# Edge pipeline of a GNN layer: four h2 slots, fewer per-step semaphore waits, and precomputed step values on ACT, DVE and PE

A Trainium2 kernel in raw Bass, reviewed for correctness before it was run.

## The reference

~~~python
import numpy as np
import jax
import jax.numpy as jnp
def _softmax(x, axis=-1):
    return jax.nn.softmax(x, axis=axis)
def _gelu(x):
    return jax.nn.gelu(x, approximate=True)
def _silu(x):
    return jax.nn.silu(x)
def _sigmoid(x):
    return jax.nn.sigmoid(x)
def _layernorm(x, axis=-1, eps=1e-05):
    m = jnp.mean(x, axis=axis, keepdims=True)
    v = jnp.var(x, axis=axis, keepdims=True)
    return (x - m) / jnp.sqrt(v + eps)
def _scatter_add(tgt, idx, src, axis=0):
    return tgt.at[idx].add(src)
def _segment_sum(src, seg, n):
    return jax.ops.segment_sum(src, seg, n)
kernel_name = 'mk_gnn_resnorm_d1_gnn_r8_3ff2d0'
def setup_inputs(seed: int=0):
    np.random.seed(seed)
    _w = jnp.asarray
    def _rec_inputs():
        import jax
        import jax.numpy as jnp
        _gk = jax.random.key(seed)
        x = -0.0003713 + 1 * jax.random.normal(jax.random.fold_in(_gk, 1), (6250, 128), jnp.float32)
        _s = jax.random.randint(jax.random.fold_in(_gk, 2), (50000,), 0, 6250, jnp.int32)
        _d = jax.random.randint(jax.random.fold_in(_gk, 3), (50000,), 0, 6250, jnp.int32)
        _loop = jnp.arange(6250, dtype=jnp.int32)
        src = jnp.concatenate([_s, _d, _loop])
        dst = jnp.concatenate([_d, _s, _loop])
        _o = jnp.argsort(dst, stable=True)
        src = src[_o]
        dst = dst[_o]
        edge_attr_5 = 0.000254407 + 0.99978 * jax.random.normal(jax.random.fold_in(_gk, 11), (106250, 5), jnp.float32)
        return (x, src, dst, edge_attr_5)
    x, src, dst, edge_attr_5 = _rec_inputs()
    def _L0_gnn_setup():
        import jax, jax.numpy as jnp
        import numpy as np
        N_NODES = 12500
        N_EDGES = 200000
        D_IN = 128
        D_MSG = 128
        D_HID = 128
        D_EDGE = 5
        D_CAT = D_IN + D_MSG
        D_U1, D_U2, D_OUT = (214, 172, 128)
        def _leaky(x):
            return jax.nn.leaky_relu(x, negative_slope=0.01)
        key = jax.random.key(seed)
        ks = jax.random.split(key, 12)
        def kaiming(k, shape):
            fan_in = shape[1]
            gain = np.sqrt(2.0 / (1.0 + 0.01 ** 2))
            return jax.random.normal(k, shape, dtype=jnp.float32) * (gain / np.sqrt(fan_in))
        x = jax.random.normal(ks[0], (N_NODES, D_IN), dtype=jnp.float32)
        edge_index = jax.random.randint(ks[1], (2, N_EDGES), 0, N_NODES, dtype=jnp.int64)
        edge_attr = jax.random.normal(ks[2], (N_EDGES, D_EDGE), dtype=jnp.float32)
        return {'x': x, 'edge_index': edge_index, 'edge_attr': edge_attr, 'Wm1': kaiming(ks[3], (D_HID, D_EDGE)), 'bm1': jnp.zeros((D_HID,), jnp.float32), 'Wm2': kaiming(ks[4], (D_HID, D_HID)), 'bm2': jnp.zeros((D_HID,), jnp.float32), 'Wm3': kaiming(ks[5], (D_MSG, D_HID)), 'bm3': jnp.zeros((D_MSG,), jnp.float32), 'ln_g': jnp.ones((D_CAT,), jnp.float32), 'ln_b': jnp.zeros((D_CAT,), jnp.float32), 'Wu1': kaiming(ks[6], (D_U1, D_CAT)), 'bu1': jnp.zeros((D_U1,), jnp.float32), 'Wu2': kaiming(ks[7], (D_U2, D_U1)), 'bu2': jnp.zeros((D_U2,), jnp.float32), 'Wu3': kaiming(ks[8], (D_OUT, D_U2)), 'bu3': jnp.zeros((D_OUT,), jnp.float32)}
    _L0_gnn_all = _L0_gnn_setup()
    _L0_gnn_in = {k: v for k, v in _L0_gnn_all.items() if k in ('Wm1', 'bm1', 'Wm2', 'bm2', 'Wm3', 'bm3', 'ln_g', 'ln_b', 'Wu1', 'bu1', 'Wu2', 'bu2', 'Wu3', 'bu3')}
    del _L0_gnn_all
    return {'x': x, 'src': src, 'dst': dst, 'edge_attr_5': edge_attr_5, 'L0_gnn_Wm1': _L0_gnn_in['Wm1'], 'L0_gnn_bm1': _L0_gnn_in['bm1'], 'L0_gnn_Wm2': _L0_gnn_in['Wm2'], 'L0_gnn_bm2': _L0_gnn_in['bm2'], 'L0_gnn_Wm3': _L0_gnn_in['Wm3'], 'L0_gnn_bm3': _L0_gnn_in['bm3'], 'L0_gnn_ln_g': _L0_gnn_in['ln_g'], 'L0_gnn_ln_b': _L0_gnn_in['ln_b'], 'L0_gnn_Wu1': _L0_gnn_in['Wu1'], 'L0_gnn_bu1': _L0_gnn_in['bu1'], 'L0_gnn_Wu2': _L0_gnn_in['Wu2'], 'L0_gnn_bu2': _L0_gnn_in['bu2'], 'L0_gnn_Wu3': _L0_gnn_in['Wu3'], 'L0_gnn_bu3': _L0_gnn_in['bu3']}
def reference(x, src, dst, edge_attr_5, L0_gnn_Wm1, L0_gnn_bm1, L0_gnn_Wm2, L0_gnn_bm2, L0_gnn_Wm3, L0_gnn_bm3, L0_gnn_ln_g, L0_gnn_ln_b, L0_gnn_Wu1, L0_gnn_bu1, L0_gnn_Wu2, L0_gnn_bu2, L0_gnn_Wu3, L0_gnn_bu3):
    import jax
    import jax.numpy as jnp
    def _L0_gnn_ref(x, edge_index, edge_attr, Wm1, bm1, Wm2, bm2, Wm3, bm3, ln_g, ln_b, Wu1, bu1, Wu2, bu2, Wu3, bu3):
        import jax, jax.numpy as jnp
        import numpy as np
        N_NODES = 12500
        N_EDGES = 200000
        D_IN = 128
        D_MSG = 128
        D_HID = 128
        D_EDGE = 5
        D_CAT = D_IN + D_MSG
        D_U1, D_U2, D_OUT = (214, 172, 128)
        def _leaky(x):
            return jax.nn.leaky_relu(x, negative_slope=0.01)
        h = _leaky(edge_attr @ Wm1.T + bm1)
        h = _leaky(h @ Wm2.T + bm2)
        msg = h @ Wm3.T + bm3
        dst = edge_index[1]
        aggr = jax.ops.segment_sum(msg, dst, num_segments=x.shape[0])
        cat = jnp.concatenate([x, aggr], axis=-1)
        mu = jnp.mean(cat, axis=-1, keepdims=True)
        var = jnp.mean((cat - mu) ** 2, axis=-1, keepdims=True)
        nrm = (cat - mu) * jax.lax.rsqrt(var + 1e-05) * ln_g + ln_b
        u = _leaky(nrm @ Wu1.T + bu1)
        u = _leaky(u @ Wu2.T + bu2)
        return u @ Wu3.T + bu3
    edge_index = jnp.stack([src, dst])
    x = _layernorm(x + _L0_gnn_ref(x, edge_index, edge_attr_5, L0_gnn_Wm1, L0_gnn_bm1, L0_gnn_Wm2, L0_gnn_bm2, L0_gnn_Wm3, L0_gnn_bm3, L0_gnn_ln_g, L0_gnn_ln_b, L0_gnn_Wu1, L0_gnn_bu1, L0_gnn_Wu2, L0_gnn_bu2, L0_gnn_Wu3, L0_gnn_bu3), axis=-1)
    return x
_drawn_inputs = setup_inputs
def setup_inputs(seed=0):
    import zlib
    import numpy as np
    out = dict(_drawn_inputs(seed))
    spreads = {'L0_gnn_bm1': (0.0, 0.1),
     'L0_gnn_bm2': (0.0, 0.1),
     'L0_gnn_bm3': (0.0, 0.1),
     'L0_gnn_ln_g': (1.0, 0.2),
     'L0_gnn_ln_b': (0.0, 0.1),
     'L0_gnn_bu1': (0.0, 0.1),
     'L0_gnn_bu2': (0.0, 0.1),
     'L0_gnn_bu3': (0.0, 0.1)}
    factors = {}
    for name, (base, spread) in spreads.items():
        noise = np.random.default_rng([zlib.crc32(name.encode()), seed]).standard_normal(out[name].shape)
        drawn = base * np.exp(spread * noise) if base else spread * noise
        out[name] = jnp.asarray(drawn.astype(out[name].dtype))
    for name, factor in factors.items():
        out[name] = (out[name] * factor).astype(out[name].dtype)
    return out
~~~

## The kernel before

This version passed the check below.

Parts that the change does not touch are left out, as marked.

~~~python
import concourse.bass as bass
from concourse import mybir
from contextlib import ExitStack
import numpy as np
F32 = mybir.dt.float32
F32R = mybir.dt.float32r
BF16 = mybir.dt.bfloat16
I32 = mybir.dt.int32
ALU = mybir.AluOpType
ACT = mybir.ActivationFunctionType
AX = mybir.AxisListType
NODES, EDGES, D, DE = 6250, 106250, 128, 5
U1, U2 = 214, 172
P = 128
GT = 4
GE = GT * P
PIECE = 8192
PIECES = -(-EDGES // PIECE)
EPAD = PIECES * PIECE
GROUPS = EPAD // GE
TILES = EPAD // P
R = DE + 1
K54 = 9 * R
PC = R * PIECE // P
CHUNK = 2048
CG = CHUNK // GE
BODY = 2 * CG
TURNS = GROUPS // BODY
PG = PIECE // GE
W = D + 1
WH = D + 2
WL = WH + D
WIN = 64
NT = -(-NODES // P)
LASTROWS = NODES - (NT - 1) * P
ST = 4
SUPERS = -(-NT // ST)
H1, H2 = U1 // 2, U2 // 2
NB = 7
SLOPE = 0.01
EPS = 1e-5
def gnn_kernel(nc, ea, dst_t, dst_g, x, wm1, wm1t, bm1, wm2t, bm2, wm3t, bm3, ln_g, ln_b,
               wu1t, bu1, wu2t, bu2, wu3t, bu3, out):
    ctx = ExitStack()
    with ctx:
        def sb(name, shape, dt=F32):
            return ctx.enter_context(nc.sbuf_tensor(name, shape, dt))
        def sem(name):
            return ctx.enter_context(nc.semaphore(name))
        parts_dram = nc.dram_tensor("parts_dram", [PIECES, K54, PIECE], BF16)
        wparts_dram = nc.dram_tensor("wparts_dram", [3 * R, 2 * D], BF16)
        meta_dram = nc.dram_tensor("meta_dram", [3, GROUPS], I32)
        ps = ctx.enter_context(nc.psum_tensor("ps", [P, 8, 512], F32))
        ident = sb("ident", [P, P])
        iota = sb("iota", [P, P])
        w1n = sb("w1n", [P, R])
        w1t = sb("w1t", [R, D])
        b2row = sb("b2row", [R, D])
        lin = sb("lin", [R, D])
        wres = sb("wres", [R, 2, D])
        wpart = sb("wpart", [R, 3, 2, D], BF16)
        w54 = sb("w54", [K54, 2, D], BF16)
        w2t = sb("w2t", [D, D])
        w3t = sb("w3t", [D, D])
        bm3b = sb("bm3b", [P, D])
        lng = sb("lng", [P, 2])
        lnb = sb("lnb", [P, 2])
        wu1 = sb("wu1", [P, 2, U1])
        wu2 = sb("wu2", [H1, 2, U2])
        wu3 = sb("wu3", [H2, 2, D])
        bu1c = sb("bu1c", [H1, 2])
        bu2c = sb("bu2c", [H2, 2])
        bu3b = sb("bu3b", [P, D])
        half = sb("half", [P, ST])
        eps = sb("eps", [P, ST])
        ea_sb = sb("ea_sb", [P, PC])
        zero_pc = sb("zero_pc", [P, PC])
        ea_part = sb("ea_part", [P, 3, PC], BF16)
        gmin = sb("gmin", [GROUPS // 2, 2], I32)
        gmax = sb("gmax", [GROUPS // 2, 2], I32)
        gpar = sb("gpar", [GROUPS // 2, 2], I32)
        ghalf = sb("ghalf", [GROUPS // 2, 2], I32)
        gmeta = sb("gmeta", [GROUPS // 2, 3, 2], I32)
        base_b = sb("base_b", [P, GROUPS], I32)
        meta_row = sb("meta_row", [1, 2 * GROUPS], I32)
        span_max = sb("span_max", [1, 1], I32)
        flag = sb("flag", [1, 1], I32)
        dst_sb = sb("dst_sb", [P, TILES], I32)
        dst_rel = sb("dst_rel", [P, TILES])
        a54 = sb("a54", [K54, 2, CHUNK], BF16)
        shared = sb("shared", [P, 4, 2, GE])
        h1, relu2, h2 = (shared[:, n, :, :] for n in range(3))
        h2_parts = sb("h2_parts", [P, 4, GT, WL], F32R)
        onehot = sb("onehot", [P, 2, GE], F32R)
        acc = sb("acc", [P, 2, NT, W])
        shift = sb("shift", [P, NT, W])
        x_sb = sb("x_sb", [P, NT, D])
        xb = sb("xb", [P, 2, ST, D])
        agg = sb("agg", [P, 2, ST, W])
        aggT = sb("aggT", [P, ST * P])
        msg = sb("msg", [P, 2, ST, D])
        bn = sb("bn", [P, ST, 12])
        mv = sb("mv", [P, ST, 2])
        rstd = sb("rstd", [P, 2, ST])
        mrs = sb("mrs", [P, 2, ST])
        nrm = sb("nrm", [P, 2, ST, 2 * D])
        nrmT = sb("nrmT", [P, 2, ST * P])
        z1, u1 = (shared[0:H1, n, :, :] for n in range(2))
        z2, u2 = (shared[0:H2, n, :, :] for n in range(2, 4))
        y = sb("y", [P, 2, ST, D])
        ybn = sb("ybn", [P, ST, 6])
        ymv = sb("ymv", [P, ST, 2])
        yrstd = sb("yrstd", [P, 2, ST])
        ymrs = sb("ymrs", [P, 2, ST])
        o_sb = sb("o_sb", [P, 2, ST, D])
        gdst = shift[0:GROUPS // 2, :, :].rearrange("p a b -> p (a b)")[:, 0:2 * GE].bitcast(I32)\
            .rearrange("p (a e) -> p a e", a=2)
        node_iota = shift[:, :, :].rearrange("p a b -> p (a b)")[:, 0:NT * P]
        weights_in = sem("weights_in")
        late_in = sem("late_in")
        b2row_zero = sem("b2row_zero")
        b2row_in = sem("b2row_in")
        x_zero = sem("x_zero")
        ea_in = sem("ea_in")
        dst_in = sem("dst_in")
        consts = sem("consts")
        pool_ident = sem("pool_ident")
        lin_mm = sem("lin_mm")
        wsplit = sem("wsplit")
        w54_in = sem("w54_in")
# ... lines 131 to 142 left out
        s1_done = sem("s1_done")
        h1_ready = sem("h1_ready")
        s2_done = sem("s2_done")
        relu2_ready = sem("relu2_ready")
        h2_ready = sem("h2_ready")
        hi_ready = sem("hi_ready")
        lo_ready = sem("lo_ready")
        acc_hi_done = sem("acc_hi_done")
        onehot_ready = sem("onehot_ready")
        s3_done = sem("s3_done")
        acc_done = sem("acc_done")
        g_tile_in = sem("g_tile_in")
        g_iota = sem("g_iota")
# ... lines 156 to 194 left out
        N_WEIGHTS, N_LATE = 5, 14
# ... lines 196 to 210 left out
        def _(sp):
# ... lines 212 to 250 left out
            with sp.If(general < 1):
                def load_chunk(q, k, free):
                    if free:
                        sp.wait_ge(s2_done, q * PG + CG * (k - 1))
                    sp.dma_start(a54[:, k % 2, :], parts_dram[bass.ds(q, 1), :, k * CHUNK:(k + 1) * CHUNK]
                                 .rearrange("q r n -> (q r) n")).then_inc(chunk_in[k % 2], 16)
                def feed(q, first, store, load):
                    sp.wait_ge(parts_out, 48 * (q + 1))
                    load_chunk(q, 0, not first)
                    load_chunk(q, 1, not first)
                    load_chunk(q, 2, True)
                    if store:
# ... lines 263 to 287 left out
                        sp.wait_ge(g_s2_done, q * (PIECE // P) + k + 1)
                        sp.dma_start(a54[:, 0, 0:P], parts_dram[bass.ds(q, 1), :, bass.ds(k * P, P)]
                                     .rearrange("q r n -> (q r) n")).then_inc(g_tile_in, 16)
            sp.wait_ge(edges_done, 1)
            for n, (a, b) in enumerate([(0, 2 * ST), (2 * ST, NT)]):
                lo = max(a, 1)
                sp.dma_start(shift[0:WIN, lo:b, :], acc[WIN:P, 1, lo - 1:b - 1, :]).then_inc(shift_in[n], 16)
                sp.dma_start(shift[WIN:P, a:b, :], acc[0:WIN, 1, a:b, :]).then_inc(shift_in[n], 16)
            for s in range(SUPERS):
                t0 = s * ST * P
                sp.wait_ge(out_ready, s + 1)
                if s < SUPERS - 1:
                    sp.dma_start(out[t0:t0 + ST * P, :].rearrange("(t p) f -> p t f", p=P), o_sb[:, s % 2, :, :])\
                        .then_inc(out_stored[s % 2], 16)
                else:
                    sp.dma_start(out[t0:NODES, :], o_sb[0:LASTROWS, s % 2, 0, :]).then_inc(out_stored[s % 2], 16)
            sp.wait_ge(out_stored[0], 16 * ((SUPERS + 1) // 2))
            sp.wait_ge(out_stored[1], 16 * (SUPERS // 2))
        @block.scalar
        def _(act):
            act.dma_start(w1n[:, 0:DE], wm1).then_inc(weights_in, 16)
            act.dma_start(w1n[:, DE:R], bm1.rearrange("(p a) -> p a", a=1)).then_inc(weights_in, 16)
            act.dma_start(w1t[0:DE, :], wm1t).then_inc(weights_in, 16)
            act.dma_start(w1t[DE:R, :], bm1.rearrange("(a p) -> a p", a=1)).then_inc(weights_in, 16)
            act.dma_start(w2t[:, :], wm2t).then_inc(weights_in, 16)
            act.wait_ge(b2row_zero, 1)
            act.dma_start(b2row[DE:R, :], bm2.rearrange("(a p) -> a p", a=1)).then_inc(b2row_in, 16)
            act.wait_ge(wsplit, 6)
            act.dma_start(wparts_dram.ap().rearrange("(k r) n -> r k n", r=R),
                          wpart[:, :, :, :].rearrange("r k h n -> r k (h n)")).then_inc(wparts_out, 16)
            act.wait_ge(wparts_out, 16)
            act.dma_start(w54[:, :, :].rearrange("k h n -> k (h n)"),
                          wparts_dram.ap().partition_broadcast(3)).then_inc(w54_in, 16)
            act.wait_ge(flag_ready, 1)
            general = act.value_load(flag[0:1, 0:1], min_val=0, max_val=1)
            with act.If(general < 1):
                def first_relu(g, j, peeled):
                    act.wait_ge(s1_done, g + 1)
                    if not (peeled and g < 2):
                        act.wait_ge(s2_done, g - 1)
                    act.activation(h1[:, j % 2, :], ps[:, j % 2, :], ACT.Relu, scale=1.0 - SLOPE).then_inc(h1_ready, 1)
                def second_relu(g, j, peeled):
                    act.wait_ge(s2_done, g + 1)
                    if not (peeled and g < 2):
                        act.wait_ge(h2_ready, g - 1)
                    act.activation(relu2[:, j % 2, :], ps[:, 2 + j % 2, :], ACT.Relu, scale=1.0 - SLOPE)\
                        .then_inc(relu2_ready, 1)
                def high_part(g, j, peeled):
                    act.wait_ge(h2_ready, g + 1)
                    if not (peeled and g < 4):
                        act.wait_ge(s3_done, g - 3)
                    act.activation(h2_parts[:, j % 4, :, 0:D], h2[:, j % 2, :].rearrange("p (t f) -> p t f", t=GT),
                                   ACT.Copy).then_inc(hi_ready, 1)
                def act_edge_step(s, j, peeled, last=False):
                    if not (peeled and s < 2) and not (last and s - 2 >= GROUPS):
                        second_relu(s - 2, (j - 2) % BODY, peeled)
                    if not (peeled and s < 3):
                        high_part(s - 3, (j - 3) % BODY, peeled)
                    if not last:
                        first_relu(s, j, peeled)
                for j in range(BODY):
                    act_edge_step(j, j, True)
                with act.Fori(1, TURNS) as i:
                    for j in range(BODY):
                        act_edge_step(i * BODY + j, j, False)
                for j in range(3):
                    act_edge_step(GROUPS + j, j, True, True)
            with act.Else():
                with act.Fori(0, TILES) as t:
                    act.wait_ge(g_s1_done, t + 1)
                    act.activation(h1[:, 0, 0:P], ps[:, 0, 0:P], ACT.Relu, scale=1.0 - SLOPE).then_inc(g_h1_ready, 1)
                    act.wait_ge(g_s2_done, t + 2)
                    act.activation(relu2[:, 0, 0:P], ps[:, 1, 0:P], ACT.Relu, scale=1.0 - SLOPE).then_inc(g_relu2_ready, 1)
                    act.wait_ge(g_h2_ready, t + 1)
                    act.activation(h2_parts[:, 0, 0, 0:D], h2[:, 0, 0:P], ACT.Copy).then_inc(g_hi_ready, 1)
            act.wait_ge(late_in, 16 * N_LATE)
            def copy_aggT(s, q, static):
                nt = tiles_of(s, q, static)
                act.wait_ge(a1_done, s + q + 1)
                if static is None or static + q >= 1:
                    act.wait_ge(a2_done, s + q)
                act.activation(aggT[:, 0:nt * P], ps[:, 0, 0:nt * P], ACT.Copy).then_inc(aggT_ready, 1)
            def scale_nrmT(s, static):
                n = tiles_of(s, 0, static) * P
                if static is None or static >= 1:
                    act.wait_ge(u1_done, 2 * s)
                for h in range(2):
                    act.wait_ge(t_done, 2 * s + h + 1)
                    act.activation(nrmT[:, h, 0:n], ps[:, 1 + h, 0:n], ACT.Identity,
                                   bias=lnb[:, h:h + 1], scale=lng[:, h:h + 1]).then_inc(nrmT_ready, 1)
            def add_bias(s, static, done, read, z, bank, bias, rows, ready):
                n = tiles_of(s, 0, static) * P
                for h in range(2):
# ... lines 381 to 427 left out
        def _(pool):
            pool.memset(b2row[:, :], 0.0).then_inc(b2row_zero, 1)
            pool.iota(iota[:, :], pattern=[[1, P]], base=0, channel_multiplier=0,
                      allow_small_or_imprecise_dtypes=True).then_inc(consts, 1)
            pool.memset(zero_pc[:, :], 0.0).then_inc(split_step, 1)
            def split_quarter(q, n, first):
                pool.wait_ge(split_step, 3 * q + n + 1)
                if n == 0:
                    pool.wait_ge(ea_in, 16 * (q + 1))
                    if not first:
                        pool.wait_ge(parts_out, 48 * q)
                    pool.tensor_tensor(ea_part[:, 0, :], ea_sb[:, :], zero_pc[:, :], ALU.add).then_inc(split_step, 1)
                elif n == 1:
                    pool.tensor_tensor(ea_sb[:, :], ea_sb[:, :], ea_part[:, 0, :], ALU.subtract).then_inc(split_step, 1)
                elif n == 2:
                    pool.tensor_tensor(ea_part[:, 1, :], ea_sb[:, :], zero_pc[:, :], ALU.add).then_inc(split_step, 1)
                else:
                    pool.tensor_tensor(ea_part[:, 2, :], ea_sb[:, :], ea_part[:, 1, :], ALU.subtract).then_inc(parts_ready, 1)
            def split_piece(q, first):
                for n in range(4):
                    split_quarter(q, n, first)
            split_piece(0, True)
            pool.memset(h2_parts[:, :, :, D:D + 1].bitcast(F32), 1.0).then_inc(ones_ready, 1)
            pool.memset(h2_parts[:, :, :, D + 1:WH].bitcast(F32), 0.0).then_inc(ones_ready, 1)
            pool.memset(x_sb[:, NT - 1, :], 0.0).then_inc(x_zero, 1)
            pool.memset(ident[:, :], 0.0).then_inc(pool_ident, 1)
            pool.wait_ge(pool_ident, 1)
            pool.affine_select(out=ident[:, :], in_=ident[:, :], compare_op=ALU.not_equal, fill=1.0,
                               base=0, pattern=[[-1, P]], channel_multiplier=1).then_inc(pool_ident, 1)
            pool.memset(half[:, :], -0.5).then_inc(consts, 1)
            pool.memset(eps[:, :], EPS).then_inc(consts, 1)
            pool.memset(acc[:, 1, :, :], 0.0).then_inc(acc_zero, 1)
            pool.memset(acc[:, 0, NT // 2:NT, :], 0.0).then_inc(acc_zero, 1)
            pool.wait_ge(flag_ready, 1)
            general = pool.value_load(flag[0:1, 0:1], min_val=0, max_val=1)
            with pool.If(general < 1):
                def low_part(g, j):
                    pool.wait_ge(hi_ready, g + 1)
                    pool.tensor_tensor(h2_parts[:, j % 4, :, WH:WL], h2[:, j % 2, :].rearrange("p (t f) -> p t f", t=GT),
                                       h2_parts[:, j % 4, :, 0:D].bitcast(F32), ALU.subtract).then_inc(lo_ready, 1)
                def piece_turn(q, split):
                    for j in range(PG):
                        if split and j % 2 == 0 and j < 8:
                            split_quarter(q + 1, j // 2, False)
                        low_part(q * PG + j, j)
                piece_turn(0, True)
                with pool.Fori(1, PIECES - 1) as q:
                    piece_turn(q, True)
                piece_turn(PIECES - 1, False)
            with pool.Else():
                pool.iota(node_iota, pattern=[[1, NT * P]], base=0, channel_multiplier=0,
                          allow_small_or_imprecise_dtypes=True).then_inc(g_iota, 1)
                with pool.Fori(1, PIECES) as q:
                    split_piece(q, False)
                with pool.Fori(0, TILES) as t:
                    pool.wait_ge(g_hi_ready, t + 1)
                    pool.tensor_tensor(h2_parts[:, 0, 0, WH:WL], h2[:, 0, 0:P], h2_parts[:, 0, 0, 0:D].bitcast(F32),
                                       ALU.subtract).then_inc(g_lo_ready, 1)
            pool.wait_ge(late_in, 16 * N_LATE)
            pool.wait_ge(consts, 3)
            def add_bu3(s, par, static):
                nt = tiles_of(s, 0, static)
                if static is None or static >= 2:
                    pool.wait_ge(y_ready, s - 1)
                pool.tensor_tensor(xb[:, par, 0:nt, :], x_sb[:, bass.ds(from_tile(s, 0), nt), :],
                                   bu3b[:, :].unsqueeze(1).to_broadcast([P, nt, D]), ALU.add).then_inc(xb_ready, 1)
            def scales(n, nt, b, ready, step, used, used_per, used_from, mv_, r, m, done):
                pool.wait_ge(ready, n + 1)
                if used_from:
                    pool.wait_ge(used, (n - 1) * used_per)
                pool.tensor_tensor(r[:, b, 0:nt], mv_[:, 0:nt, 1], eps[:, 0:nt], ALU.add).then_inc(step, 1)
                pool.tensor_scalar(m[:, b, 0:nt], mv_[:, 0:nt, 0], -1.0, None, ALU.mult).then_inc(step, 1)
                pool.wait_ge(step, 3 * n + 2)
                pool.tensor_tensor(r[:, b, 0:nt], r[:, b, 0:nt], half[:, 0:nt], ALU.pow).then_inc(step, 1)
                pool.wait_ge(step, 3 * n + 3)
                pool.tensor_tensor(m[:, b, 0:nt], m[:, b, 0:nt], r[:, b, 0:nt], ALU.mult).then_inc(done, 1)
            def pool_step(s, par, has, static):
# ... lines 505 to 514 left out
        def _(dve):
# ... lines 516 to 521 left out
            dve.tensor_scalar(ghalf[:, :], gmin[:, :], 7, None, ALU.logical_shift_right).then_inc(meta_step, 1)
            dve.wait_ge(meta_step, 4)
            dve.tensor_tensor(gmeta[:, 2, :], gmax[:, :], gmeta[:, 0, :], ALU.subtract).then_inc(meta_step, 1)
            dve.scalar_tensor_tensor(out=gmeta[:, 1, :], in0=gpar[:, :], scalar=float(NT), in1=ghalf[:, :],
                                     op0=ALU.mult, op1=ALU.add).then_inc(meta_step, 1)
            dve.wait_ge(lin_mm, 1)
            dve.wait_ge(b2row_in, 16)
            dve.scalar_tensor_tensor(out=wres[:, 1, :], in0=ps[0:R, 7, 0:D], scalar=SLOPE, in1=b2row[:, :],
                                     op0=ALU.mult, op1=ALU.add)
            dve.tensor_copy(wres[:, 0, :], w1t[:, :]).then_inc(wsplit, 1)
            dve.wait_ge(wsplit, 1)
            for part in range(3):
                dve.tensor_copy(wpart[:, part, :, :], wres[:, :, :]).then_inc(wsplit, 1)
                if part < 2:
                    dve.wait_ge(wsplit, 2 + 2 * part)
                    dve.tensor_tensor(wres[:, :, :], wres[:, :, :], wpart[:, part, :, :], ALU.subtract).then_inc(wsplit, 1)
                    dve.wait_ge(wsplit, 3 + 2 * part)
            dve.memset(acc[:, 0, 0:NT // 2, :], 0.0).then_inc(acc_zero, 1)
            dve.wait_ge(meta_in, 32)
            dve.tensor_reduce(span_max[:, :], meta_row[:, GROUPS:2 * GROUPS], AX.X, ALU.max).then_inc(meta_step, 1)
            dve.wait_ge(meta_step, 7)
            dve.tensor_scalar(flag[:, :], span_max[:, :], float(P), None, ALU.is_ge).then_inc(flag_ready, 1)
            dve.tensor_tensor(dst_rel[:, :].rearrange("p (g t) -> p g t", t=GT),
                              dst_sb[:, :].rearrange("p (g t) -> p g t", t=GT),
                              base_b[:, :].unsqueeze(2).to_broadcast([P, GROUPS, GT]),
                              ALU.subtract).then_inc(rel_ready, 1)
            dve.wait_ge(acc_zero, 3)
            dve.wait_ge(rel_ready, 1)
            dve.wait_ge(consts, 1)
            dve.wait_ge(flag_ready, 1)
            general = dve.value_load(flag[0:1, 0:1], min_val=0, max_val=1)
            def leaky(out_, in_):
                return dve.scalar_tensor_tensor(out=out_, in0=in_, scalar=SLOPE, in1=in_, op0=ALU.mult, op1=ALU.max)
            def leaky_sum(out_, z, relu):
                return dve.scalar_tensor_tensor(out=out_, in0=z, scalar=SLOPE, in1=relu, op0=ALU.mult, op1=ALU.add)
            with dve.If(general < 1):
                def second_leaky(g, j, peeled):
                    dve.wait_ge(relu2_ready, g + 1)
                    if not (peeled and g < 2):
                        dve.wait_ge(lo_ready, g - 1)
                    leaky_sum(h2[:, j % 2, :], ps[:, 2 + j % 2, :], relu2[:, j % 2, :]).then_inc(h2_ready, 1)
                def make_onehot(g, j, peeled):
                    if not (peeled and g < 2):
                        dve.wait_ge(s3_done, g - 1)
                    dve.tensor_tensor(onehot[:, j % 2, :].rearrange("p (t n) -> p t n", n=P),
                                      iota[:, :].unsqueeze(1).to_broadcast([P, GT, P]),
                                      dst_rel[:, bass.ds(g * GT, GT)].unsqueeze(2).to_broadcast([P, GT, P]),
                                      ALU.is_equal).then_inc(onehot_ready, 1)
                def window(g):
                    slot = dve.value_load(meta_row[0:1, bass.ds(g, 1)], min_val=0, max_val=2 * NT - 1)
                    return acc[:, :, :, :].rearrange("p a b c -> p (a b) c")[:, bass.ds(slot, 1), :]\
                        .rearrange("p a c -> p (a c)")
                def add_high(g, j, peeled, dst):
                    dve.wait_ge(s3_done, g + 1)
                    if not (peeled and g < 1):
                        dve.wait_ge(acc_done, g)
                    dve.tensor_tensor(dst, ps[:, 4 + j % 4, 0:W], dst, ALU.add).then_inc(acc_hi_done, 1)
                def add_low(g, j, dst):
                    dve.wait_ge(acc_hi_done, g + 1)
                    dst = dst[:, 0:D]
                    dve.tensor_tensor(dst, ps[:, 4 + j % 4, WH:WL], dst, ALU.add).then_inc(acc_done, 1)
                LAG = 6
                def dve_edge_step(s, j, peeled, last=False):
                    adds = not (peeled and s < LAG)
                    if adds:
                        dst = window(s - LAG)
                        add_high(s - LAG, (j - LAG) % BODY, peeled, dst)
                    if not (peeled and s < 1) and not (last and s - 1 >= GROUPS):
                        second_leaky(s - 1, (j - 1) % BODY, peeled)
                    if adds:
                        add_low(s - LAG, (j - LAG) % BODY, dst)
                    if not (peeled and s < 3) and not (last and s - 3 >= GROUPS):
                        make_onehot(s - 3, (j - 3) % BODY, peeled)
                for j in range(BODY):
                    dve_edge_step(j, j, True)
                with dve.Fori(1, TURNS) as i:
                    for j in range(BODY):
                        dve_edge_step(i * BODY + j, j, False)
                for j in range(LAG):
                    dve_edge_step(GROUPS + j, j, True, True)
                dve.wait_ge(acc_done, GROUPS)
            with dve.Else():
                dve.wait_ge(g_iota, 1)
                with dve.Fori(0, TILES) as t:
                    dve.wait_ge(g_relu2_ready, t + 1)
                    leaky_sum(h2[:, 0, 0:P], ps[:, 1, 0:P], relu2[:, 0, 0:P]).then_inc(g_h2_ready, 1)
                    for w in range(NB):
                        n = t * NB + w
                        dve.tensor_scalar(onehot[:, :, :].rearrange("p a b -> p (a b)")[:, 0:NB * P],
                                          node_iota[:, w * NB * P:(w + 1) * NB * P],
                                          dst_sb[:, bass.ds(t, 1)], None, ALU.is_equal).then_inc(g_onehot, 1)
                        dve.wait_ge(g_s3_done, n + 1)
                        for bank, (a, b) in enumerate([(0, 3), (3, 6), (6, NB)]):
                            dst = acc[:, 0, w * NB + a:w * NB + b, :]
                            last = dve.tensor_tensor(
                                dst, ps[:, 2 + bank, 0:(b - a) * WH].rearrange("p (a c) -> p a c", c=WH)[:, :, 0:W],
                                dst, ALU.add)
                        last.then_inc(g_acc_done, 1)
                        dve.wait_ge(g_acc_done, n + 1)
            dve.memset(shift[0:WIN, 0, :], 0.0).then_inc(edges_done, 1)
            dve.wait_ge(late_in, 16 * N_LATE)
            dve.wait_ge(shift_in[0], 32)
            dve.wait_ge(edges_done, 1)
            def gather(s, q, par, static):
                nt = tiles_of(s, q, static)
                t0 = from_tile(s, q)
                b = 1 - par
                if static is not None and static + q == 2:
                    dve.wait_ge(shift_in[1], 32)
                if static is None or static + q >= 2:
                    dve.wait_ge(a1_done, s + q - 1)
# ... lines 633 to 663 left out
            def mlp_leaky(s, static, z_ready, read, read_per, u, z, ready):
                n = tiles_of(s, 0, static) * P
                for h in range(2):
                    if h == 0 and (static is None or static >= 1):
                        dve.wait_ge(read, read_per * s)
                    dve.wait_ge(z_ready, 2 * s + h + 1)
# ... lines 670 to 683 left out
                    last = dve.bn_stats(ybn[:, t, :], y[:, b, t, :])
                last.then_inc(ybn_ready, 1)
            def y_moments(s, q, par, static):
                nt = tiles_of(s, q, static)
                for t in range(nt):
                    last = dve.bn_aggr(ymv[:, t, :], ybn[:, t, :])
                last.then_inc(ystats_ready, 1)
            def dve_step(s, par, has, static):
                if has(-1):
                    residual(s, -1, par, static)
                    dve.wait_ge(ybn_ready, s)
                if has(2):
                    x_stats(s, 2, static)
                if has(-1):
                    y_moments(s, -1, par, static)
                if has(0):
                    mlp_leaky(s, static, z1_ready, u2_done, 2, u1, z1, u1_ready)
                if has(2):
                    messages(s, 2, par, static)
                    dve.wait_ge(bn_ready, s + 3)
                if has(3):
                    gather(s, 3, par, static)
                if has(2):
                    moments(s, 2, par, static)
                if has(0):
                    mlp_leaky(s, static, z2_ready, u3_done, 1, u2, z2, u2_ready)
            node_steps(dve, dve_step, -3, SUPERS)
        @block.tensor
        def _(pe):
            pe.wait_ge(weights_in, 16 * N_WEIGHTS)
            pe.matmul(ps[0:R, 7, 0:D], w1n[:, :], w2t[:, :], start=True, stop=True).then_inc(lin_mm, 1)
            pe.wait_ge(w54_in, 16)
            pe.wait_ge(flag_ready, 1)
            general = pe.value_load(flag[0:1, 0:1], min_val=0, max_val=1)
            with pe.If(general < 1):
                def layer1(g, j, turn, peeled):
                    if j % CG == 0:
                        pe.wait_ge(chunk_in[j // CG], 16 * (turn + 1))
                    if not (peeled and g < 2):
                        pe.wait_ge(h1_ready, g - 1)
                    e0 = (j % CG) * GE
                    pe.matmul(ps[:, j % 2, :], w54[:, 0, :], a54[:, j // CG, e0:e0 + GE],
                              start=True, stop=True).then_inc(s1_done, 1)
                def layer2(g, j, peeled):
                    pe.wait_ge(h1_ready, g + 1)
                    if not (peeled and g < 2):
                        pe.wait_ge(h2_ready, g - 1)
                    for t in range(GT):
                        pe.matmul(ps[:, 2 + j % 2, t * P:(t + 1) * P], h1[:, j % 2, t * P:(t + 1) * P],
                                  w2t[:, :], start=t == 0, stop=False, skip_group_check=True)
                    for t in range(GT):
                        e0 = (j % CG) * GE + t * P
                        last = pe.matmul(ps[:, 2 + j % 2, t * P:(t + 1) * P], a54[:, j // CG, e0:e0 + P],
                                         w54[:, 1, :], start=False, stop=True, skip_group_check=True)
                    last.then_inc(s2_done, 1)
                def edge_sum(g, j, peeled):
                    pe.wait_ge(lo_ready, g + 1)
                    pe.wait_ge(onehot_ready, g + 1)
                    if not (peeled and g < 4):
                        pe.wait_ge(acc_done, g - 3)
                    for t in range(GT):
                        last = pe.matmul(ps[:, 4 + j % 4, 0:WL], onehot[:, j % 2, t * P:(t + 1) * P],
                                         h2_parts[:, j % 4, t, :], start=t == 0, stop=t == GT - 1)
                    last.then_inc(s3_done, 1)
                LAG = 5
                def pe_edge_step(s, j, turn, peeled, last=False):
                    if not (peeled and s < 2) and not (last and s - 2 >= GROUPS):
                        layer2(s - 2, (j - 2) % BODY, peeled)
                    if not last:
                        layer1(s, j, turn, peeled)
                    if not (peeled and s < LAG):
                        edge_sum(s - LAG, (j - LAG) % BODY, peeled)
                pe.wait_ge(ones_ready, 2)
                for j in range(BODY):
                    pe_edge_step(j, j, 0, True)
                with pe.Fori(1, TURNS) as i:
                    for j in range(BODY):
                        pe_edge_step(i * BODY + j, j, i, False)
                for j in range(LAG):
                    pe_edge_step(GROUPS + j, j, None, True, True)
            with pe.Else():
                pe.wait_ge(ones_ready, 2)
                pe.sem_inc(g_s2_done, 1)
                with pe.Fori(0, TILES) as t:
                    pe.wait_ge(g_tile_in, 16 * (t + 1))
                    pe.matmul(ps[:, 0, 0:P], w54[:, 0, :], a54[:, 0, 0:P], start=True, stop=True).then_inc(g_s1_done, 1)
                    pe.wait_ge(g_h1_ready, t + 1)
                    pe.matmul(ps[:, 1, 0:P], a54[:, 0, 0:P], w54[:, 1, :], start=True, stop=False)
                    pe.matmul(ps[:, 1, 0:P], h1[:, 0, 0:P], w2t[:, :], start=False, stop=True).then_inc(g_s2_done, 1)
                    pe.wait_ge(g_lo_ready, t + 1)
                    for w in range(NB):
                        pe.wait_ge(g_onehot, t * NB + w + 1)
                        for k in range(NB):
                            c0 = (k % 3) * WH
                            hot = onehot[:, k * P // GE, k * P % GE:k * P % GE + P]
                            pe.matmul(ps[:, 2 + k // 3, c0:c0 + WH], hot, h2_parts[:, 0, 0, 0:WH], start=True, stop=False)
                            last = pe.matmul(ps[:, 2 + k // 3, c0:c0 + D], hot, h2_parts[:, 0, 0, WH:WL],
                                             start=False, stop=True)
                        last.then_inc(g_s3_done, 1)
            pe.wait_ge(pool_ident, 2)
            pe.wait_ge(late_in, 16 * N_LATE)
            def transpose_agg(s, q, par, static):
                nt = tiles_of(s, q, static)
                pe.wait_ge(agg_ready, s + q + 1)
                if static is None or static + q >= 1:
# ... lines 789 to 819 left out
            def last_layer(s, q, static):
# ... lines 821 to 823 left out
                for k in range(2):
                    pe.wait_ge(u2_ready, 2 * (s + q) + k + 1)
                    for t in range(nt):
                        last = pe.matmul(ps[:, 7, t * P:(t + 1) * P], u2[:, k, t * P:(t + 1) * P], wu3[:, k, :],
                                         start=k == 0 and t == 0, stop=k == 1, skip_group_check=True)
                last.then_inc(u3_done, 1)
            def pe_step(s, par, has, static):
# ... lines 831 to 843 left out
def kernel(x, src, dst, edge_attr_5, L0_gnn_Wm1, L0_gnn_bm1, L0_gnn_Wm2, L0_gnn_bm2, L0_gnn_Wm3, L0_gnn_bm3,
# ... lines 845 to 869 left out
    args = [nc.dram_tensor(f"in_{k}", a.shape, mybir.dt.from_np(a.dtype), kind="ExternalInput").ap()
            for k, a in arrays.items()]
    out = nc.dram_tensor("out", (NODES, D), F32, kind="ExternalOutput").ap()
# ... lines 873 to 876 left out
~~~

## The change

The edge loop spends sequencer time on waits that other waits already imply, because each engine runs its stages in a fixed staggered order. The change widens `h2` from two to four slots by using the fourth plane of `shared`, which is idle during the edge phase. It then drops the buffer-reuse waits in `first_relu`, `second_relu`, `high_part`, `second_leaky`, `make_onehot`, `layer1`, `layer2` and `edge_sum`. It also evaluates the commonly used step expressions once per step with `compute_val`, so that the remaining waits and slices can share them.

~~~diff
--- before.py
+++ after.py
@@ -88,9 +88,10 @@
         dst_sb = sb("dst_sb", [P, TILES], I32)
         dst_rel = sb("dst_rel", [P, TILES])
         a54 = sb("a54", [K54, 2, CHUNK], BF16)
         shared = sb("shared", [P, 4, 2, GE])
-        h1, relu2, h2 = (shared[:, n, :, :] for n in range(3))
+        h1, relu2 = (shared[:, n, :, :] for n in range(2))
+        h2 = shared[:, 2:4, :, :].rearrange("p a b e -> p (a b) e")
         h2_parts = sb("h2_parts", [P, 4, GT, WL], F32R)
         onehot = sb("onehot", [P, 2, GE], F32R)
         acc = sb("acc", [P, 2, NT, W])
         shift = sb("shift", [P, NT, W])
@@ -322,24 +323,21 @@
             general = act.value_load(flag[0:1, 0:1], min_val=0, max_val=1)
             with act.If(general < 1):
                 def first_relu(g, j, peeled):
                     act.wait_ge(s1_done, g + 1)
-                    if not (peeled and g < 2):
-                        act.wait_ge(s2_done, g - 1)
                     act.activation(h1[:, j % 2, :], ps[:, j % 2, :], ACT.Relu, scale=1.0 - SLOPE).then_inc(h1_ready, 1)
                 def second_relu(g, j, peeled):
                     act.wait_ge(s2_done, g + 1)
-                    if not (peeled and g < 2):
-                        act.wait_ge(h2_ready, g - 1)
                     act.activation(relu2[:, j % 2, :], ps[:, 2 + j % 2, :], ACT.Relu, scale=1.0 - SLOPE)\
                         .then_inc(relu2_ready, 1)
                 def high_part(g, j, peeled):
                     act.wait_ge(h2_ready, g + 1)
-                    if not (peeled and g < 4):
-                        act.wait_ge(s3_done, g - 3)
-                    act.activation(h2_parts[:, j % 4, :, 0:D], h2[:, j % 2, :].rearrange("p (t f) -> p t f", t=GT),
+                    act.activation(h2_parts[:, j % 4, :, 0:D], h2[:, j % 4, :].rearrange("p (t f) -> p t f", t=GT),
                                    ACT.Copy).then_inc(hi_ready, 1)
                 def act_edge_step(s, j, peeled, last=False):
+                    if not peeled:
+                        for value in (s - 1, s - 2, s + 1):
+                            act.compute_val(value)
                     if not (peeled and s < 2) and not (last and s - 2 >= GROUPS):
                         second_relu(s - 2, (j - 2) % BODY, peeled)
                     if not (peeled and s < 3):
                         high_part(s - 3, (j - 3) % BODY, peeled)
@@ -462,9 +460,9 @@
             general = pool.value_load(flag[0:1, 0:1], min_val=0, max_val=1)
             with pool.If(general < 1):
                 def low_part(g, j):
                     pool.wait_ge(hi_ready, g + 1)
-                    pool.tensor_tensor(h2_parts[:, j % 4, :, WH:WL], h2[:, j % 2, :].rearrange("p (t f) -> p t f", t=GT),
+                    pool.tensor_tensor(h2_parts[:, j % 4, :, WH:WL], h2[:, j % 4, :].rearrange("p (t f) -> p t f", t=GT),
                                        h2_parts[:, j % 4, :, 0:D].bitcast(F32), ALU.subtract).then_inc(lo_ready, 1)
                 def piece_turn(q, split):
                     for j in range(PG):
                         if split and j % 2 == 0 and j < 8:
@@ -556,14 +554,10 @@
                 return dve.scalar_tensor_tensor(out=out_, in0=z, scalar=SLOPE, in1=relu, op0=ALU.mult, op1=ALU.add)
             with dve.If(general < 1):
                 def second_leaky(g, j, peeled):
                     dve.wait_ge(relu2_ready, g + 1)
-                    if not (peeled and g < 2):
-                        dve.wait_ge(lo_ready, g - 1)
-                    leaky_sum(h2[:, j % 2, :], ps[:, 2 + j % 2, :], relu2[:, j % 2, :]).then_inc(h2_ready, 1)
-                def make_onehot(g, j, peeled):
-                    if not (peeled and g < 2):
-                        dve.wait_ge(s3_done, g - 1)
+                    leaky_sum(h2[:, j % 4, :], ps[:, 2 + j % 2, :], relu2[:, j % 2, :]).then_inc(h2_ready, 1)
+                def make_onehot(g, j):
                     dve.tensor_tensor(onehot[:, j % 2, :].rearrange("p (t n) -> p t n", n=P),
                                       iota[:, :].unsqueeze(1).to_broadcast([P, GT, P]),
                                       dst_rel[:, bass.ds(g * GT, GT)].unsqueeze(2).to_broadcast([P, GT, P]),
                                       ALU.is_equal).then_inc(onehot_ready, 1)
@@ -582,17 +576,20 @@
                     dve.tensor_tensor(dst, ps[:, 4 + j % 4, WH:WL], dst, ALU.add).then_inc(acc_done, 1)
                 LAG = 6
                 def dve_edge_step(s, j, peeled, last=False):
                     adds = not (peeled and s < LAG)
+                    if not peeled:
+                        for value in (s, s - LAG, s - LAG + 1):
+                            dve.compute_val(value)
                     if adds:
                         dst = window(s - LAG)
                         add_high(s - LAG, (j - LAG) % BODY, peeled, dst)
                     if not (peeled and s < 1) and not (last and s - 1 >= GROUPS):
                         second_leaky(s - 1, (j - 1) % BODY, peeled)
                     if adds:
                         add_low(s - LAG, (j - LAG) % BODY, dst)
                     if not (peeled and s < 3) and not (last and s - 3 >= GROUPS):
-                        make_onehot(s - 3, (j - 3) % BODY, peeled)
+                        make_onehot(s - 3, (j - 3) % BODY)
                 for j in range(BODY):
                     dve_edge_step(j, j, True)
                 with dve.Fori(1, TURNS) as i:
                     for j in range(BODY):
@@ -718,17 +715,13 @@
             with pe.If(general < 1):
                 def layer1(g, j, turn, peeled):
                     if j % CG == 0:
                         pe.wait_ge(chunk_in[j // CG], 16 * (turn + 1))
-                    if not (peeled and g < 2):
-                        pe.wait_ge(h1_ready, g - 1)
                     e0 = (j % CG) * GE
                     pe.matmul(ps[:, j % 2, :], w54[:, 0, :], a54[:, j // CG, e0:e0 + GE],
                               start=True, stop=True).then_inc(s1_done, 1)
                 def layer2(g, j, peeled):
                     pe.wait_ge(h1_ready, g + 1)
-                    if not (peeled and g < 2):
-                        pe.wait_ge(h2_ready, g - 1)
                     for t in range(GT):
                         pe.matmul(ps[:, 2 + j % 2, t * P:(t + 1) * P], h1[:, j % 2, t * P:(t + 1) * P],
                                   w2t[:, :], start=t == 0, stop=False, skip_group_check=True)
                     for t in range(GT):
@@ -738,16 +731,17 @@
                     last.then_inc(s2_done, 1)
                 def edge_sum(g, j, peeled):
                     pe.wait_ge(lo_ready, g + 1)
                     pe.wait_ge(onehot_ready, g + 1)
-                    if not (peeled and g < 4):
-                        pe.wait_ge(acc_done, g - 3)
                     for t in range(GT):
                         last = pe.matmul(ps[:, 4 + j % 4, 0:WL], onehot[:, j % 2, t * P:(t + 1) * P],
                                          h2_parts[:, j % 4, t, :], start=t == 0, stop=t == GT - 1)
                     last.then_inc(s3_done, 1)
                 LAG = 5
                 def pe_edge_step(s, j, turn, peeled, last=False):
+                    if not peeled:
+                        for value in (s - 1, s - 4):
+                            pe.compute_val(value)
                     if not (peeled and s < 2) and not (last and s - 2 >= GROUPS):
                         layer2(s - 2, (j - 2) % BODY, peeled)
                     if not last:
                         layer1(s, j, turn, peeled)
~~~

## The check

The check is the build for the chip, then a run in the instruction-level simulator with its race detector on. The run must end, and the outputs must be finite and agree with the reference within bounds. The ways it can end:

A. it passes
B. a data race: two accesses to the same memory (SBUF, PSUM or DRAM) that nothing orders, a PSUM bank conflict among them
C. a semaphore race: a wait that different increments can meet, or an increment or clear that is not ordered with a wait and can change what the wait sees
D. deadlock or hang: instructions wait on each other for ever, whether the build finds the cycle, the simulator stops, or the run times out
E. NaN or inf turns up in an output or on the way
F. wrong values: finite, but they differ from the reference by more than the check allows
G. a read of memory that was never written or still holds another tile's data, or an access out of bounds
H. the build refuses the kernel: no space, an operand or instruction that the hardware rules do not allow, or a check of the builder such as low-precision accumulation
I. the chip stops the program with an error

## The review, before the run

Program order per step s:
- ACT: `second_relu(s-2)`, `high_part(s-3)`, `first_relu(s)`.
- PE: `layer2(s-2)`, `layer1(s)`, `edge_sum(s-5)`.
- DVE: `add_high(s-6)`, `second_leaky(s-1)`, `add_low(s-6)`, `make_onehot(s-3)`.

BODY = 8, PIECES = 13, GROUPS = 208, TURNS = 26. Each deleted wait must follow from a remaining one, in the fill and drain steps as well as in the loop.

**Implied everywhere**
- `first_relu(g)` overwrites `h1[g%2]`. `second_relu(g-2)`, just before it on ACT, waits for s2_done >= g-1. Safe.
- `second_relu(g)` overwrites `relu2[g%2]`. `high_part(g-2)`, one ACT step earlier, waits for h2_ready >= g-1. Safe.
- `high_part(g)` overwrites `h2_parts[g%4]`. `second_relu(g+1)` has waited for `layer2(g+1)`, which PE runs after `edge_sum(g-4)`. At g=207 that wait is absent, but the earlier s2_done >= 208 covers `edge_sum(203)`. Safe.
- `second_leaky(g)` overwrites `h2[g%4]`. relu2_ready >= g+1 implies `layer2(g)`, which follows `edge_sum(g-4)`, which waited for `low_part(g-4)`. `high_part(g-4)` precedes `second_relu(g)` on ACT. Safe.
- `layer1(g)` overwrites bank g%2. `layer2(g-2)`, just before it, waits for h1_ready >= g-1. Safe.
- `edge_sum(g)` overwrites bank 4+g%4. onehot_ready >= g+1 comes from DVE step g+3, after `add_low(g-4)`. Safe.
- The new `h2` slots share memory with `u2`, but DVE writes `u2` only after `dve.wait_ge(acc_done, GROUPS)`. The merge "p (a b) e" is contiguous, and `h2[:, 0, 0:P]` keeps its place in the general path.

**layer2, the least trusted place**

`layer2(g)` overwrites PSUM bank 2+g%2, which `second_leaky(g-2)` reads on DVE. The deleted line was `pe.wait_ge(h2_ready, g - 1)`. In steady state PE step g+1 ran `edge_sum(g-4)`, which waited for onehot_ready >= g-3. `make_onehot(g-4)` follows `second_leaky(g-2)` in the same DVE step, so the order holds.

That proof needs an `edge_sum` before `layer2(g)`, so g >= 4. The first `edge_sum` is in PE step 5, after `layer2(3)`. The old guard exempted only g < 2, so g = 2 and g = 3 did wait.

- g=2: in PE step 4 `layer2(2)` has only `pe.wait_ge(h1_ready, g + 1)`, that is 3. `first_relu(2)` follows `second_relu(0)` on ACT, and `high_part` has not yet run. Nothing PE has waited for includes `second_leaky(0)`. PE writes `ps[:, 2, :]` while DVE may still read it.
- g=3: `first_relu(3)` follows `high_part(0)`, which proves only `second_leaky(0)`. `second_leaky(1)` on bank 3 is unordered.

The timing is close. Both `second_leaky(0)` and `first_relu(2)` can start once `second_relu(0)` ends. By the cycle table in the Trainium skill's "VectorE: DVE Perf Modes", DVE needs about (120+512)/0.96 = 658 ns and ACT about (172+512)/1.2 = 570 ns. `layer2(2)` can therefore open before the read ends. The skill's "PSUM — Partial Sum Buffer" page says hardware does not arbitrate such a same-bank overlap.

**make_onehot, in the drain**

`make_onehot(g)` overwrites `onehot[g%2]`, which `edge_sum(g-2)` reads. In steady state `second_leaky(g+2)`, just before it, implies `layer2(g+2)` and so `edge_sum(g-2)`. In drain steps s = 209 and 210 `second_leaky` is skipped. At s = 209 `add_high(203)` waits for s3_done >= 204, but `make_onehot(206)` needs `edge_sum(204)`, which is 205. At s = 210 `make_onehot(207)` needs `edge_sum(205)` and has only `edge_sum(204)`. This is a second unordered pair.

**Other risks**

Removing waits adds no cycle, and increment counts are unchanged. `compute_val` only evaluates expressions, so a build refusal is a small risk. Arithmetic and dtypes are unchanged.

Chances: A 4, B 90, C 1, D 1, E 0.5, F 1, G 0.5, H 2, I 0.
Forecast: B

## The result

The version failed with a data race.

~~~text
PsumBankConflict: PSUM bank conflict (core 0): PE WRITE(ps) and the earlier DVE READ(ps) both use PSUM bank 2, partitions 0-31, and nothing orders them: the earlier instruction is DVE instruction #19 and engine PE is only synchronized with DVE instructions through #17. Two engines may not access one 2048-byte PSUM bank within the same 32-partition quadrant at the same time, reads included and whether or not their bytes overlap (here partitions 0-127 on DVE and 0-127 on PE): the bank is one single-ported RAM per partition and the hardware does not arbitrate. On trn2 the NEFF runs to completion and NRT reports TRAINIUM_NC_ERROR_TYPE_PSUM_COLLISION (NRT_EXEC_COMPLETED_WITH_ERR, code 1004), a colliding read can return corrupted data and a colliding Activation or DVE write is mostly dropped; measured for every pairing of a PE write, an Activation read or write and a DVE read or write in one block, clean across quadrants and across banks. Order the two with a semaphore wait, or put them on different banks. (neuron-cc's scheduler fences such pairs, in a pass concourse does not run; Tile serializes the accesses to each PSUM bank.)
Prior Instruction I-1433 : DVE TensorScalarPtr wait:S[relu2_ready]>=1 out=[dt.float32@shared_set+2048:[[4096, 128], [1, 512]]] in=[dt.float32@ps_set+1024:[[4096, 128], [1, 512]], 0.01, dt.float32@shared_set+1024:[[4096, 128], [1, 512]]] op0=AluOpType.mult reverse0=False op1=AluOpType.add reverse1=False apply_transpose=False is_tensor_scalar_addr=False is_scalar_tensor_tensor=True is_tensor_tensor_scan=False negate_second_output=False  update:S[h2_ready]++1
Current Instruction I-2568 :  PE Matmult wait:S[h1_ready]>=3 out=[dt.float32@ps_set+1024:[[4096, 128], [1, 128]]] in=[dt.float32@w2t_set:[[128, 128], [1, 128]], dt.float32@shared_set:[[4096, 128], [1, 128]]] start_tensor_calc=True stop_tensor_calc=False tile_size=(128, 128) tile_position=(0, 0) 
~~~

## The repair

A later version passed the same check. Against the failing version:

~~~diff
--- before.py
+++ after.py
@@ -316,39 +316,39 @@
             act.wait_ge(wsplit, 6)
             act.dma_start(wparts_dram.ap().rearrange("(k r) n -> r k n", r=R),
                           wpart[:, :, :, :].rearrange("r k h n -> r k (h n)")).then_inc(wparts_out, 16)
             act.wait_ge(wparts_out, 16)
             act.dma_start(w54[:, :, :].rearrange("k h n -> k (h n)"),
                           wparts_dram.ap().partition_broadcast(3)).then_inc(w54_in, 16)
             act.wait_ge(flag_ready, 1)
             general = act.value_load(flag[0:1, 0:1], min_val=0, max_val=1)
             with act.If(general < 1):
-                def first_relu(g, j, peeled):
+                def first_relu(g, j):
                     act.wait_ge(s1_done, g + 1)
                     act.activation(h1[:, j % 2, :], ps[:, j % 2, :], ACT.Relu, scale=1.0 - SLOPE).then_inc(h1_ready, 1)
-                def second_relu(g, j, peeled):
+                def second_relu(g, j):
                     act.wait_ge(s2_done, g + 1)
                     act.activation(relu2[:, j % 2, :], ps[:, 2 + j % 2, :], ACT.Relu, scale=1.0 - SLOPE)\
                         .then_inc(relu2_ready, 1)
-                def high_part(g, j, peeled):
+                def high_part(g, j):
                     act.wait_ge(h2_ready, g + 1)
                     act.activation(h2_parts[:, j % 4, :, 0:D], h2[:, j % 4, :].rearrange("p (t f) -> p t f", t=GT),
                                    ACT.Copy).then_inc(hi_ready, 1)
                 def act_edge_step(s, j, peeled, last=False):
                     if not peeled:
                         for value in (s - 1, s - 2, s + 1):
                             act.compute_val(value)
                     if not (peeled and s < 2) and not (last and s - 2 >= GROUPS):
-                        second_relu(s - 2, (j - 2) % BODY, peeled)
+                        second_relu(s - 2, (j - 2) % BODY)
                     if not (peeled and s < 3):
-                        high_part(s - 3, (j - 3) % BODY, peeled)
+                        high_part(s - 3, (j - 3) % BODY)
                     if not last:
-                        first_relu(s, j, peeled)
+                        first_relu(s, j)
                 for j in range(BODY):
                     act_edge_step(j, j, True)
                 with act.Fori(1, TURNS) as i:
                     for j in range(BODY):
                         act_edge_step(i * BODY + j, j, False)
                 for j in range(3):
                     act_edge_step(GROUPS + j, j, True, True)
             with act.Else():
                 with act.Fori(0, TILES) as t:
@@ -547,22 +547,24 @@
             dve.wait_ge(rel_ready, 1)
             dve.wait_ge(consts, 1)
             dve.wait_ge(flag_ready, 1)
             general = dve.value_load(flag[0:1, 0:1], min_val=0, max_val=1)
             def leaky(out_, in_):
                 return dve.scalar_tensor_tensor(out=out_, in0=in_, scalar=SLOPE, in1=in_, op0=ALU.mult, op1=ALU.max)
             def leaky_sum(out_, z, relu):
                 return dve.scalar_tensor_tensor(out=out_, in0=z, scalar=SLOPE, in1=relu, op0=ALU.mult, op1=ALU.add)
             with dve.If(general < 1):
-                def second_leaky(g, j, peeled):
+                def second_leaky(g, j):
                     dve.wait_ge(relu2_ready, g + 1)
                     leaky_sum(h2[:, j % 4, :], ps[:, 2 + j % 2, :], relu2[:, j % 2, :]).then_inc(h2_ready, 1)
-                def make_onehot(g, j):
+                def make_onehot(g, j, last):
+                    if last:
+                        dve.wait_ge(s3_done, g - 1)
                     dve.tensor_tensor(onehot[:, j % 2, :].rearrange("p (t n) -> p t n", n=P),
                                       iota[:, :].unsqueeze(1).to_broadcast([P, GT, P]),
                                       dst_rel[:, bass.ds(g * GT, GT)].unsqueeze(2).to_broadcast([P, GT, P]),
                                       ALU.is_equal).then_inc(onehot_ready, 1)
                 def window(g):
                     slot = dve.value_load(meta_row[0:1, bass.ds(g, 1)], min_val=0, max_val=2 * NT - 1)
                     return acc[:, :, :, :].rearrange("p a b c -> p (a b) c")[:, bass.ds(slot, 1), :]\
                         .rearrange("p a c -> p (a c)")
                 def add_high(g, j, peeled, dst):
@@ -578,23 +580,23 @@
                 def dve_edge_step(s, j, peeled, last=False):
                     adds = not (peeled and s < LAG)
                     if not peeled:
                         for value in (s, s - LAG, s - LAG + 1):
                             dve.compute_val(value)
                     if adds:
                         dst = window(s - LAG)
                         add_high(s - LAG, (j - LAG) % BODY, peeled, dst)
                     if not (peeled and s < 1) and not (last and s - 1 >= GROUPS):
-                        second_leaky(s - 1, (j - 1) % BODY, peeled)
+                        second_leaky(s - 1, (j - 1) % BODY)
                     if adds:
                         add_low(s - LAG, (j - LAG) % BODY, dst)
                     if not (peeled and s < 3) and not (last and s - 3 >= GROUPS):
-                        make_onehot(s - 3, (j - 3) % BODY)
+                        make_onehot(s - 3, (j - 3) % BODY, last)
                 for j in range(BODY):
                     dve_edge_step(j, j, True)
                 with dve.Fori(1, TURNS) as i:
                     for j in range(BODY):
                         dve_edge_step(i * BODY + j, j, False)
                 for j in range(LAG):
                     dve_edge_step(GROUPS + j, j, True, True)
                 dve.wait_ge(acc_done, GROUPS)
             with dve.Else():
@@ -707,52 +709,54 @@
             node_steps(dve, dve_step, -3, SUPERS)
         @block.tensor
         def _(pe):
             pe.wait_ge(weights_in, 16 * N_WEIGHTS)
             pe.matmul(ps[0:R, 7, 0:D], w1n[:, :], w2t[:, :], start=True, stop=True).then_inc(lin_mm, 1)
             pe.wait_ge(w54_in, 16)
             pe.wait_ge(flag_ready, 1)
             general = pe.value_load(flag[0:1, 0:1], min_val=0, max_val=1)
             with pe.If(general < 1):
-                def layer1(g, j, turn, peeled):
+                def layer1(g, j, turn):
                     if j % CG == 0:
                         pe.wait_ge(chunk_in[j // CG], 16 * (turn + 1))
                     e0 = (j % CG) * GE
                     pe.matmul(ps[:, j % 2, :], w54[:, 0, :], a54[:, j // CG, e0:e0 + GE],
                               start=True, stop=True).then_inc(s1_done, 1)
                 def layer2(g, j, peeled):
+                    if peeled and 2 <= g < 4:
+                        pe.wait_ge(h2_ready, g - 1)
                     pe.wait_ge(h1_ready, g + 1)
                     for t in range(GT):
                         pe.matmul(ps[:, 2 + j % 2, t * P:(t + 1) * P], h1[:, j % 2, t * P:(t + 1) * P],
                                   w2t[:, :], start=t == 0, stop=False, skip_group_check=True)
                     for t in range(GT):
                         e0 = (j % CG) * GE + t * P
                         last = pe.matmul(ps[:, 2 + j % 2, t * P:(t + 1) * P], a54[:, j // CG, e0:e0 + P],
                                          w54[:, 1, :], start=False, stop=True, skip_group_check=True)
                     last.then_inc(s2_done, 1)
-                def edge_sum(g, j, peeled):
+                def edge_sum(g, j):
                     pe.wait_ge(lo_ready, g + 1)
                     pe.wait_ge(onehot_ready, g + 1)
                     for t in range(GT):
                         last = pe.matmul(ps[:, 4 + j % 4, 0:WL], onehot[:, j % 2, t * P:(t + 1) * P],
                                          h2_parts[:, j % 4, t, :], start=t == 0, stop=t == GT - 1)
                     last.then_inc(s3_done, 1)
                 LAG = 5
                 def pe_edge_step(s, j, turn, peeled, last=False):
                     if not peeled:
                         for value in (s - 1, s - 4):
                             pe.compute_val(value)
                     if not (peeled and s < 2) and not (last and s - 2 >= GROUPS):
                         layer2(s - 2, (j - 2) % BODY, peeled)
                     if not last:
-                        layer1(s, j, turn, peeled)
+                        layer1(s, j, turn)
                     if not (peeled and s < LAG):
-                        edge_sum(s - LAG, (j - LAG) % BODY, peeled)
+                        edge_sum(s - LAG, (j - LAG) % BODY)
                 pe.wait_ge(ones_ready, 2)
                 for j in range(BODY):
                     pe_edge_step(j, j, 0, True)
                 with pe.Fori(1, TURNS) as i:
                     for j in range(BODY):
                         pe_edge_step(i * BODY + j, j, i, False)
                 for j in range(LAG):
                     pe_edge_step(GROUPS + j, j, None, True, True)
             with pe.Else():
~~~

## Why

The fault is the wait deleted from `layer2`: `if not (peeled and g < 2):` with `pe.wait_ge(h2_ready, g - 1)`. It kept `layer2(g)` from overwriting PSUM bank 2+g%2 before `second_leaky(g-2)` had read it.

The message can be placed by its operands.
- The DVE instruction waits for relu2_ready >= 1, reads `ps` at element 1024 (bank 2 at 512 elements per bank) and `shared` at 1024 (`relu2` slot 0), and writes `shared` at 2048 (`h2` slot 0). That is `second_leaky(0)`.
- The PE instruction waits for h1_ready >= 3, reads `h1` slot 0 and writes 128 columns at element 1024. That is the first matmul of `layer2(2)`, in PE step 4.

The chain runs as follows:
1. `layer2(0)` raises s2_done to 1.
2. ACT runs `second_relu(0)`, which raises relu2_ready to 1.
3. `second_leaky(0)` may now start on DVE. On ACT, `first_relu(2)` comes next and needs only s1_done >= 3.
4. `first_relu(2)` raises h1_ready to 3, which opens `layer2(2)`.

Steps 3 and 4 are two branches from the same event, and no semaphore PE has waited on passes through `second_leaky(0)`. The tool's line "engine PE is only synchronized with DVE instructions through #17" agrees, since the read is #19.

In the steady loop the order does hold. `edge_sum(g-4)`, one PE step before `layer2(g)`, waits for onehot_ready >= g-3. `make_onehot(g-4)` runs on DVE after `second_leaky(g-2)` in the same step. The first `edge_sum` is in PE step 5, so this cover starts at `layer2(4)`. Groups 2 and 3 lie between the old exemption, g < 2, and that point. For g = 3, `high_part(0)` precedes `first_relu(3)` and proves `second_leaky(0)`, but not `second_leaky(1)` on bank 3.

The lines of the repair that remove the reported conflict are `if peeled and 2 <= g < 4:` and `pe.wait_ge(h2_ready, g - 1)`. They ask for h2_ready >= 1 and >= 2, which are exactly the completions of `second_leaky(0)` and `second_leaky(1)`. This is a real ordering edge and a cure, not a silencing of the check. Placing it before the h1_ready wait changes nothing, because both stand before the first matmul.

The repair also gives `make_onehot` a `last` argument and `dve.wait_ge(s3_done, g - 1)` in the drain. That closes a different gap. At s = 209, `make_onehot(206)` needs `edge_sum(204)`, s3_done >= 205, while `add_high(203)` proves only 204. At s = 210 the need is 206 and the proof 205. At s = 208 the wait is redundant, since `second_leaky(207)` is still there and implies `edge_sum(203)`. The failing run stopped at the PSUM conflict, so no run shown reports this second gap.

The remaining lines only drop the unused `peeled` parameter from `first_relu`, `second_relu`, `high_part`, `second_leaky`, `layer1` and `edge_sum`. The four `h2` slots, the `compute_val` lines and the deletion of the other waits stay in the version that passes.

The evidence does not settle whether the two instructions actually overlapped in simulated time. The message speaks of missing order. No run of a version with only the `layer2` wait restored is shown.

## On a chip

It can do harm: the Trainium skill's "PSUM — Partial Sum Buffer" page says a TensorE write and a VectorE read in one bank and quadrant at once are not arbitrated, raise error 1004 and can return wrong data to the reader. Whether `layer2(2)` overlaps `second_leaky(0)` on a given run depends on timing, and no chip run is shown.

## The review in hindsight

The review forecast B and named the instruction pair that the tool reported. The deciding step was "That proof needs an `edge_sum` before `layer2(g)`, so g >= 4": it found the transitive order that replaced the deleted wait, then asked at which step that order begins. Comparing that with "The old guard exempted only g < 2" left g = 2 and g = 3. Walking ACT's order at PE step 4, with `first_relu(2)` after `second_relu(0)` and no `high_part` yet, then showed that nothing led back to DVE.

It applied the same test at the other end of the loop and found `make_onehot(206)` and `make_onehot(207)` without cover. The repair adds a wait there, though no run shows the checker objecting to it. The waits it judged redundant, in `first_relu`, `second_relu`, `high_part`, `second_leaky`, `layer1` and `edge_sum`, stay out of the version that passes.

## What to carry to other kernels

When a reuse wait is dropped because other waits imply it, write out the chain of waits that replaces it and find the first and last step at which every link runs. In a software pipeline the chain can pass through a stage with a longer lag, so fill steps may lack it even where the old guard did wait, and drain steps may lose it when a stage is skipped. For PSUM, check readers as well as writers by bank and quadrant, since the hardware does not arbitrate between engines there.
